# Run-time mask branch in the cross-attention score matmuls on the tensor engine, and a new hand-back signal for the output buffer

A Trainium2 kernel in raw Bass, reviewed for correctness before it was run.

## The reference

~~~python
import numpy as np
import jax
import jax.numpy as jnp
def _softmax(x, axis=-1):
    return jax.nn.softmax(x, axis=axis)
def _gelu(x):
    return jax.nn.gelu(x, approximate=True)
def _silu(x):
    return jax.nn.silu(x)
def _sigmoid(x):
    return jax.nn.sigmoid(x)
def _layernorm(x, axis=-1, eps=1e-05):
    m = jnp.mean(x, axis=axis, keepdims=True)
    v = jnp.var(x, axis=axis, keepdims=True)
    return (x - m) / jnp.sqrt(v + eps)
def _scatter_add(tgt, idx, src, axis=0):
    return tgt.at[idx].add(src)
def _segment_sum(src, seg, n):
    return jax.ops.segment_sum(src, seg, n)
kernel_name = 'mk_decoder_preln_d1_seqx_r8_dca355'
def setup_inputs(seed: int=0):
    np.random.seed(seed)
    _w = jnp.asarray
    def _rec_inputs():
        import jax
        import jax.numpy as jnp
        _rk = jax.random.key(seed)
        x = 7.22e-05 + 1 * jax.random.normal(jax.random.fold_in(_rk, 1), (8, 128, 256), jnp.float32)
        _lenS = 128 - jax.random.randint(jax.random.fold_in(_rk, 7), (8,), 0, max(1, 128 // 4) + 1, jnp.int32)
        _lenS2 = 128 - jax.random.randint(jax.random.fold_in(_rk, 8), (8,), 0, max(1, 128 // 4) + 1, jnp.int32)
        _ctx_2048P = jax.random.normal(jax.random.fold_in(_rk, 11), (8, 16, 256), jnp.float32)
        _ctx_2048c = jax.random.dirichlet(jax.random.fold_in(_rk, 511), 0.3 * jnp.ones((16,), jnp.float32), (8, 128))
        _ctx_2048t = jnp.einsum('bsk,bkd->bsd', _ctx_2048c, _ctx_2048P)
        _ctx_2048t = _ctx_2048t * jax.lax.rsqrt(jnp.mean(jnp.square(_ctx_2048t)) + 1e-12) * 0.953939
        ctx_2048 = 4.13588e-05 + 0.999923 * (_ctx_2048t + 0.3 * jax.random.normal(jax.random.fold_in(_rk, 611), (8, 128, 256), jnp.float32))
        _validS = jnp.arange(128)[None, :] < _lenS[:, None]
        _validS2 = jnp.arange(128)[None, :] < _lenS2[:, None]
        _causal = jnp.tril(jnp.ones((128, 128), dtype=bool))
        mask_1x1x2048x2048_if1 = jnp.where(jnp.ones((1, 1, 256, 256), dtype=bool), 1, 0).astype(jnp.int32)
        return (x, ctx_2048, mask_1x1x2048x2048_if1)
    x, ctx_2048, mask_1x1x2048x2048_if1 = _rec_inputs()
    def _L0_attn_setup():
        import jax, jax.numpy as jnp
        import numpy as np
        HIDDEN = 256
        NUM_HEADS = 32
        HEAD_DIM = 64
        NUM_KV = 8
        GROUP = NUM_HEADS // NUM_KV
        SCALE = HEAD_DIM ** (-0.5)
        ROPE_BASE = 10000.0
        def apply_rope(t):
            S, D = (t.shape[-2], t.shape[-1])
            inv_freq = 1.0 / ROPE_BASE ** (jnp.arange(0, D, 2, dtype=jnp.float32) / D)
            ang = jnp.arange(S, dtype=jnp.float32)[:, None] * inv_freq[None, :]
            cos, sin = (jnp.cos(ang), jnp.sin(ang))
            x1, x2 = (t[..., :D // 2], t[..., D // 2:])
            return jnp.concatenate([x1 * cos - x2 * sin, x2 * cos + x1 * sin], axis=-1)
        key = jax.random.key(seed)
        ks = jax.random.split(key, 10)
        B, S = (2, 256)
        s_in = HIDDEN ** (-0.5)
        s_o = (NUM_HEADS * HEAD_DIM) ** (-0.5)
        return {'x': jax.random.normal(ks[0], (B, S, HIDDEN), jnp.float32), 'Wq': jax.random.normal(ks[1], (NUM_HEADS * HEAD_DIM, HIDDEN), jnp.float32) * s_in, 'bq': jnp.zeros((NUM_HEADS * HEAD_DIM,), jnp.float32), 'Wk': jax.random.normal(ks[2], (NUM_KV * HEAD_DIM, HIDDEN), jnp.float32) * s_in, 'bk': jnp.zeros((NUM_KV * HEAD_DIM,), jnp.float32), 'Wv': jax.random.normal(ks[3], (NUM_KV * HEAD_DIM, HIDDEN), jnp.float32) * s_in, 'bv': jnp.zeros((NUM_KV * HEAD_DIM,), jnp.float32), 'Wo': jax.random.normal(ks[4], (HIDDEN, NUM_HEADS * HEAD_DIM), jnp.float32) * s_o, 'bo': jnp.zeros((HIDDEN,), jnp.float32), 'key_weights': jax.random.normal(ks[5], (NUM_HEADS,), jnp.float32)}
    _L0_attn_all = _L0_attn_setup()
    _L0_attn_in = {k: v for k, v in _L0_attn_all.items() if k in ('Wq', 'bq', 'Wk', 'bk', 'Wv', 'bv', 'Wo', 'bo', 'key_weights')}
    del _L0_attn_all
    def _L0_xattn_setup():
        import jax, jax.numpy as jnp
        import numpy as np
        import math
        CHANNELS = 128
        N_HEADS = 16
        K_CHANNELS = CHANNELS // N_HEADS
        ROPE_D = int(K_CHANNELS * 0.5)
        B, T = (4, 256)
        def apply_rope(x, d, base=10000.0):
            t = x.shape[2]
            theta = 1.0 / base ** (jnp.arange(0, d, 2, dtype=jnp.float32) / d)
            idx_theta = jnp.arange(t, dtype=jnp.float32)[:, None] * theta[None, :]
            idx_theta2 = jnp.concatenate([idx_theta, idx_theta], axis=-1)
            cos = jnp.cos(idx_theta2)[None, None, :, :]
            sin = jnp.sin(idx_theta2)[None, None, :, :]
            x_rope, x_pass = (x[..., :d], x[..., d:])
            d2 = d // 2
            neg_half = jnp.concatenate([-x_rope[..., d2:], x_rope[..., :d2]], axis=-1)
            x_rope = x_rope * cos + neg_half * sin
            return jnp.concatenate([x_rope, x_pass], axis=-1)
        key = jax.random.key(seed)
        ks = jax.random.split(key, 12)
        xavier = math.sqrt(6.0 / (CHANNELS + CHANNELS))
        inp = {'x': jax.random.normal(ks[0], (B, CHANNELS, T), dtype=jnp.float32), 'c': jax.random.normal(ks[1], (B, CHANNELS, T), dtype=jnp.float32), 'attn_mask': jnp.ones((1, 1, T, T), dtype=jnp.int32), 'wq': jax.random.uniform(ks[2], (CHANNELS, CHANNELS), jnp.float32, -xavier, xavier), 'bq': jnp.zeros((CHANNELS,), jnp.float32), 'wk': jax.random.uniform(ks[3], (CHANNELS, CHANNELS), jnp.float32, -xavier, xavier), 'bk': jnp.zeros((CHANNELS,), jnp.float32), 'wv': jax.random.uniform(ks[4], (CHANNELS, CHANNELS), jnp.float32, -xavier, xavier), 'bv': jnp.zeros((CHANNELS,), jnp.float32), 'wo': jax.random.normal(ks[5], (CHANNELS, CHANNELS), jnp.float32) * (1.0 / math.sqrt(CHANNELS)), 'bo': jnp.zeros((CHANNELS,), jnp.float32)}
        return inp
    _L0_xattn_all = _L0_xattn_setup()
    _L0_xattn_in = {k: v for k, v in _L0_xattn_all.items() if k in ('wq', 'bq', 'wk', 'bk', 'wv', 'bv', 'wo', 'bo')}
    del _L0_xattn_all
    def _L0_ffn_setup():
        import jax, jax.numpy as jnp
        import numpy as np
        D_MODEL = 256
        D_EXPERT = 1024
        EPS = 1e-08
        def ternary_quant(w):
            scale = jnp.mean(jnp.abs(w)) + EPS
            q = jnp.clip(jnp.round(w / scale), -1.0, 1.0) * scale
            return w + jax.lax.stop_gradient(q - w)
        key = jax.random.key(seed)
        k_x, k_up, k_gate, k_down = jax.random.split(key, 4)
        std_in = 1.0 / np.sqrt(D_MODEL)
        std_exp = 1.0 / np.sqrt(D_EXPERT)
        return {'x': jax.random.normal(k_x, (4, 256, D_MODEL), dtype=jnp.float32), 'W_up': jax.random.normal(k_up, (D_EXPERT, D_MODEL), dtype=jnp.float32) * std_in, 'W_gate': jax.random.normal(k_gate, (D_EXPERT, D_MODEL), dtype=jnp.float32) * std_in, 'W_down': jax.random.normal(k_down, (D_MODEL, D_EXPERT), dtype=jnp.float32) * std_exp}
    _L0_ffn_all = _L0_ffn_setup()
    _L0_ffn_in = {k: v for k, v in _L0_ffn_all.items() if k in ('W_up', 'W_gate', 'W_down')}
    del _L0_ffn_all
    return {'x': x, 'ctx_2048': ctx_2048, 'mask_1x1x2048x2048_if1': mask_1x1x2048x2048_if1, 'L0_attn_Wq': _L0_attn_in['Wq'], 'L0_attn_bq': _L0_attn_in['bq'], 'L0_attn_Wk': _L0_attn_in['Wk'], 'L0_attn_bk': _L0_attn_in['bk'], 'L0_attn_Wv': _L0_attn_in['Wv'], 'L0_attn_bv': _L0_attn_in['bv'], 'L0_attn_Wo': _L0_attn_in['Wo'], 'L0_attn_bo': _L0_attn_in['bo'], 'L0_attn_key_weights': _L0_attn_in['key_weights'], 'L0_xattn_wq': _L0_xattn_in['wq'], 'L0_xattn_bq': _L0_xattn_in['bq'], 'L0_xattn_wk': _L0_xattn_in['wk'], 'L0_xattn_bk': _L0_xattn_in['bk'], 'L0_xattn_wv': _L0_xattn_in['wv'], 'L0_xattn_bv': _L0_xattn_in['bv'], 'L0_xattn_wo': _L0_xattn_in['wo'], 'L0_xattn_bo': _L0_xattn_in['bo'], 'L0_ffn_W_up': _L0_ffn_in['W_up'], 'L0_ffn_W_gate': _L0_ffn_in['W_gate'], 'L0_ffn_W_down': _L0_ffn_in['W_down']}
def reference(x, ctx_2048, mask_1x1x2048x2048_if1, L0_attn_Wq, L0_attn_bq, L0_attn_Wk, L0_attn_bk, L0_attn_Wv, L0_attn_bv, L0_attn_Wo, L0_attn_bo, L0_attn_key_weights, L0_xattn_wq, L0_xattn_bq, L0_xattn_wk, L0_xattn_bk, L0_xattn_wv, L0_xattn_bv, L0_xattn_wo, L0_xattn_bo, L0_ffn_W_up, L0_ffn_W_gate, L0_ffn_W_down):
    import jax
    import jax.numpy as jnp
    def _L0_attn_ref(x, Wq, bq, Wk, bk, Wv, bv, Wo, bo, key_weights):
        import jax, jax.numpy as jnp
        import numpy as np
        HIDDEN = 256
        NUM_HEADS = 32
        HEAD_DIM = 64
        NUM_KV = 8
        GROUP = NUM_HEADS // NUM_KV
        SCALE = HEAD_DIM ** (-0.5)
        ROPE_BASE = 10000.0
        def apply_rope(t):
            S, D = (t.shape[-2], t.shape[-1])
            inv_freq = 1.0 / ROPE_BASE ** (jnp.arange(0, D, 2, dtype=jnp.float32) / D)
            ang = jnp.arange(S, dtype=jnp.float32)[:, None] * inv_freq[None, :]
            cos, sin = (jnp.cos(ang), jnp.sin(ang))
            x1, x2 = (t[..., :D // 2], t[..., D // 2:])
            return jnp.concatenate([x1 * cos - x2 * sin, x2 * cos + x1 * sin], axis=-1)
        B, S, _ = x.shape
        q = (x @ Wq.T + bq).reshape(B, S, NUM_HEADS, HEAD_DIM).transpose(0, 2, 1, 3)
        k = (x @ Wk.T + bk).reshape(B, S, NUM_KV, HEAD_DIM).transpose(0, 2, 1, 3)
        v = (x @ Wv.T + bv).reshape(B, S, NUM_KV, HEAD_DIM).transpose(0, 2, 1, 3)
        q = apply_rope(q)
        k = apply_rope(k)
        qg = q.reshape(B, NUM_KV, GROUP, S, HEAD_DIM)
        scores = jnp.einsum('bkgsd,bktd->bkgst', qg, k) * SCALE
        scores = scores * key_weights.reshape(1, NUM_KV, GROUP, 1, 1)
        causal = jnp.tril(jnp.ones((S, S), bool))
        scores = jnp.where(causal, scores, -jnp.inf)
        a = jax.nn.softmax(scores, axis=-1)
        o = jnp.einsum('bkgst,bktd->bkgsd', a, v)
        o = o.reshape(B, NUM_HEADS, S, HEAD_DIM).transpose(0, 2, 1, 3).reshape(B, S, NUM_HEADS * HEAD_DIM)
        return o @ Wo.T + bo
    def _L0_xattn_ref(x, c, attn_mask, wq, bq, wk, bk, wv, bv, wo, bo):
        import jax, jax.numpy as jnp
        import numpy as np
        import math
        CHANNELS = 128
        N_HEADS = 16
        K_CHANNELS = CHANNELS // N_HEADS
        ROPE_D = int(K_CHANNELS * 0.5)
        B, T = (4, 256)
        def apply_rope(x, d, base=10000.0):
            t = x.shape[2]
            theta = 1.0 / base ** (jnp.arange(0, d, 2, dtype=jnp.float32) / d)
            idx_theta = jnp.arange(t, dtype=jnp.float32)[:, None] * theta[None, :]
            idx_theta2 = jnp.concatenate([idx_theta, idx_theta], axis=-1)
            cos = jnp.cos(idx_theta2)[None, None, :, :]
            sin = jnp.sin(idx_theta2)[None, None, :, :]
            x_rope, x_pass = (x[..., :d], x[..., d:])
            d2 = d // 2
            neg_half = jnp.concatenate([-x_rope[..., d2:], x_rope[..., :d2]], axis=-1)
            x_rope = x_rope * cos + neg_half * sin
            return jnp.concatenate([x_rope, x_pass], axis=-1)
        b, _, t_t = x.shape
        t_s = c.shape[2]
        q = jnp.einsum('oi,bit->bot', wq, x) + bq[None, :, None]
        k = jnp.einsum('oi,bit->bot', wk, c) + bk[None, :, None]
        v = jnp.einsum('oi,bit->bot', wv, c) + bv[None, :, None]
        def split_heads(z, t):
            return z.reshape(b, N_HEADS, K_CHANNELS, t).transpose(0, 1, 3, 2)
        q = split_heads(q, t_t)
        k = split_heads(k, t_s)
        v = split_heads(v, t_s)
        q = apply_rope(q, ROPE_D)
        k = apply_rope(k, ROPE_D)
        scores = jnp.einsum('bhqc,bhkc->bhqk', q, k) / math.sqrt(K_CHANNELS)
        scores = jnp.where(attn_mask == 0, jnp.float32(-10000.0), scores)
        p_attn = jax.nn.softmax(scores, axis=-1)
        out = jnp.einsum('bhqk,bhkc->bhqc', p_attn, v)
        out = out.transpose(0, 1, 3, 2).reshape(b, CHANNELS, t_t)
        out = jnp.einsum('oi,bit->bot', wo, out) + bo[None, :, None]
        return out
    def _L0_ffn_ref(x, W_up, W_gate, W_down):
        import jax, jax.numpy as jnp
        import numpy as np
        D_MODEL = 256
        D_EXPERT = 1024
        EPS = 1e-08
        def ternary_quant(w):
            scale = jnp.mean(jnp.abs(w)) + EPS
            q = jnp.clip(jnp.round(w / scale), -1.0, 1.0) * scale
            return w + jax.lax.stop_gradient(q - w)
        wu = ternary_quant(W_up)
        wg = ternary_quant(W_gate)
        wd = ternary_quant(W_down)
        up = jnp.einsum('bsd,ed->bse', x, wu)
        gate = jnp.einsum('bsd,ed->bse', x, wg)
        hidden = jax.nn.silu(up) * gate
        return jnp.einsum('bse,de->bsd', hidden, wd)
    x = x + _L0_attn_ref(_layernorm(x, axis=-1), L0_attn_Wq, L0_attn_bq, L0_attn_Wk, L0_attn_bk, L0_attn_Wv, L0_attn_bv, L0_attn_Wo, L0_attn_bo, L0_attn_key_weights)
    x = x + _L0_xattn_ref(_layernorm(x, axis=-1), ctx_2048, mask_1x1x2048x2048_if1, L0_xattn_wq, L0_xattn_bq, L0_xattn_wk, L0_xattn_bk, L0_xattn_wv, L0_xattn_bv, L0_xattn_wo, L0_xattn_bo)
    x = x + _L0_ffn_ref(_layernorm(x, axis=-1), L0_ffn_W_up, L0_ffn_W_gate, L0_ffn_W_down)
    return x
_drawn_inputs = setup_inputs
def setup_inputs(seed=0):
    import zlib
    import numpy as np
    out = dict(_drawn_inputs(seed))
    spreads = {'L0_attn_bq': (0.0, 0.327),
     'L0_attn_bk': (0.0, 0.559),
     'L0_attn_bv': (0.0, 0.1),
     'L0_attn_bo': (0.0, 0.1),
     'L0_xattn_bq': (0.0, 0.303),
     'L0_xattn_bk': (0.0, 0.8),
     'L0_xattn_bv': (0.0, 0.1),
     'L0_xattn_bo': (0.0, 0.1)}
    factors = {}
    for name, (base, spread) in spreads.items():
        noise = np.random.default_rng([zlib.crc32(name.encode()), seed]).standard_normal(out[name].shape)
        drawn = base * np.exp(spread * noise) if base else spread * noise
        out[name] = jnp.asarray(drawn.astype(out[name].dtype))
    for name, factor in factors.items():
        out[name] = (out[name] * factor).astype(out[name].dtype)
    return out
~~~

## The kernel before

This version passed the check below.

Parts that the change does not touch are left out, as marked.

~~~python
from contextlib import ExitStack
import numpy as np
import concourse.bass as bass
from concourse import mybir
F32 = mybir.dt.float32
F16 = mybir.dt.float16
BF16 = mybir.dt.bfloat16
I32 = mybir.dt.int32
ALU = mybir.AluOpType
ACT = mybir.ActivationFunctionType
AX = mybir.AxisListType
B, S, D = 8, 128, 256
P = 128
KD = D // P
NH, NKV, HD = 32, 8, 64
GRP = NH // NKV
NPAIR = NKV // 2
XH, XC, XG = 16, 8, 4
XJ = XH // XG
T = D
TB = T // P
E = 1024
ET = E // P
BIG = 1.0e30
MROW, MSCALE = 24, 256.0
HS = 1.0 / 32
EPS_LN, EPS_Q = 1e-5, 1e-8
HUGE = 2.0 ** 100
# ... lines 29 to 37 left out
NQKV = (NH + 2 * NKV) * HD
R_K, R_V, R_Q = 0, NKV * HD, 2 * NKV * HD
R_BO, R_XBV, R_KW = NQKV, NQKV + D, NQKV + D + P
WROW = NQKV + D + P + NH
SELF_SIGNALS = dict(
    ln1=3, rstd1=1, xn1=1, xres=1, xnT_ps=1, xnT=1,
    qkv_ps=6, rope_mul=10, rope_sum=5, roped=5, hi=5, lo=5, kswap=1, v_sb=1,
    qkT_ps=6, qkT=6, s_ps=8, masked=32, expd=32, rsum=8, normed=8, pT_ps=8, pT=8, pv=8, oT=4, o_ps=1, x1=1)
REST_SIGNALS = dict(
    ln2=3, rstd2=1, xn2=1, xproj=3, xr_mul=4, xr_sum=2, xr_hi=2, xr_lo=2, xv=1, sel_ps=4, kst=2, qst=2, kz=4,
    nat_ps=16, xmax=16, mt=1, mt_ps=1, mrow=1, qaug=1, st_ps=16, xexp=16, xpv=16, oraw=4, bc_ps=4, bc=4, onorm=4,
    wo_ps=1, x2=1, ln3=3, rstd3=1, xn3=1, x3T_ps=1, x3h=1, x3l=1,
    ff_ps=4, ftanh=2, fact=2, fhid=2, fh=2, fl=2, dn_ps=1, outt=1)
CHUNKS = ["k", "v", "q0", "q1", "q2", "q3"]
ROPED = ["k", "q0", "q1", "q2", "q3"]
def self_order():
# ... lines 54 to 56 left out
    for g in range(NKV):
        o.append(("p", g))
        if g + 2 < NKV:
            o.append(("s", g + 2))
    return o + [("o", 0)]
def rest_order():
    o = [("ln2", 0), ("proj", 0), ("proj", 1), ("rope", 0), ("rope", 1), ("sel", 0), ("sel", 1), ("kz", 0)]
    o += [("nat", h) for h in range(XH)] + [("m", 0), ("st", 0), ("st", 1)]
    for h in range(XH):
        o.append(("pv", h))
        if h + 2 < XH:
            o.append(("st", h + 2))
        if h % XJ == 1 and h > XJ:
            o.append(("nrm", h // XJ - 1))
    return o + [("nrm", XG - 1), ("wo", 0), ("ln3", 0), ("t3", 0), ("ff", 0), ("ff", 1), ("down", 0)]
COST = {"ln": 1.0, "qkv": 3.0, "split": 0.5, "tr": 0.8, "s": 1.5, "p": 2.0, "o": 7.0,
        "ln2": 1.0, "proj": 1.0, "rope": 0.7, "sel": 0.5, "kz": 0.3, "nat": 0.6, "m": 1.0, "st": 0.6, "pv": 0.6,
        "nrm": 0.7, "wo": 2.0, "ln3": 1.0, "t3": 0.5, "ff": 2.5, "down": 2.0}
def merged(a, b):
    ta, tb = sum(COST[n] for n, _ in a), sum(COST[n] for n, _ in b)
    out, i, j, ca, cb = [], 0, 0, 0.0, 0.0
    while i < len(a) or j < len(b):
        hold = i < len(a) and a[i][0] == "o" and ("wo", 0) in b[j:]
        if j >= len(b) or (i < len(a) and not hold and ca / ta <= cb / tb):
            out.append(("self",) + a[i])
            ca += COST[a[i][0]]
            i += 1
        else:
            out.append(("rest",) + b[j])
            cb += COST[b[j][0]]
            j += 1
    return out
def build(nc, x, ctx, mask_n, mask_t, w_qkv, w_o, rows, cols, xw, xwo, w_up, w_gate, w_down, c32, c16, out):
    with ExitStack() as st:
        def sb(name, shape, dt=F32):
            return st.enter_context(nc.sbuf_tensor(name, shape, dt))
        def sem(name):
            return st.enter_context(nc.semaphore(name))
        k32 = sb("k32", [P, W32])
        k16 = sb("k16", [P, W16], F16)
        rowb = sb("rowb", [P, WROW])
        colb = sb("colb", [P, 5])
# ... lines 99 to 107 left out
        maskt = ffw[:, 0, 512:1024].bitcast(I32)
        nbn = sb("nbn", [P, TB, T], F16)
        nbt = sb("nbt", [P, TB, T], F16)
        bigi = sb("bigi", [P, 2, P], BF16)
        small = sb("small", [P, 32])
        flag = sb("flag", [P, 1], I32)
        half = sb("half", [P, 1])
        ones = sb("ones", [P, P])
        ident = k32[:, C32["ident"][0]:C32["ident"][1]]
        ident16 = k16[:, 0:P]
        def c(name):
            return k32[:, C32[name][0]:C32[name][1]]
        x_sb = sb("x_sb", [P, D])
        xres = sb("xres", [P, D])
# ... lines 122 to 136 left out
        pT = sb("pT", [P, 2, GRP * P])
        oT = sb("oT", [P, NPAIR, GRP, P])
        x1 = sb("x1", [P, D])
        ctx_sb = sb("ctx_sb", [P, D])
        xn2 = sb("xn2", [P, T])
        st2, mv2, rs2 = sb("st2", [P, 6]), sb("mv2", [P, 3]), sb("rs2", [P, 1])
        xr_a = sb("xr_a", [P, T])
        xr_b = sb("xr_b", [P, T])
        xr = sb("xr", [P, 2, T])
        xhl = sb("xhl", [P, 2, 2, T], F16)
        kst = sb("kst", [P, XG, T], F16)
        qst = sb("qst", [P, XG, T], F16)
        mrow = kst
        qaug = sb("qaug", [P, XG, T], F16)
        kz = sb("kz", [P, XG, XJ, T], F16)
        vaug = sb("vaug", [P, TB, XH, 32])
        xnm = sb("xnm", [P, XG, XJ, TB])
        mt = sb("mt", [P, TB, XG, P], F16)
        xpT = ffw[:, 0, 0:1024].rearrange("p (n m t) -> p n m t", n=2, m=TB)
        oraw = ffw[:, 0, 1024:2048].rearrange("p (g t) -> p g t", g=XG)
        bcs = ffw[:, 2, 0:512].rearrange("p (n t) -> p n t", n=2)
        x2 = ffw[:, 2, 512:768]
        xn3 = ffw[:, 2, 768:1024]
        st3, mv3, rs3 = sb("st3", [P, 6]), sb("mv3", [P, 3]), sb("rs3", [P, 1])
        x3 = ffw[:, 2, 1024:1280].bitcast(F16).rearrange("p (v k s) -> p v k s", v=2, k=KD)
        fe = ffw[:, 1, 0:1024].rearrange("p (f n) -> p f n", f=2)
        hid = ffw[:, 1, 1024:2048].bitcast(F16).rearrange("p (v e s) -> p v e s", v=2, e=ET)
        outt = ffw[:, 2, 1280:1536]
        PS = st.enter_context(nc.psum_tensor("PS", [P, 8, 512], F32))
        A = [PS[:, n, :] for n in range(4)]
        Bk = [PS[:, n, :] for n in range(4, 8)]
        sg = {n: sem(n) for n in (*SELF_SIGNALS, *REST_SIGNALS)}
        per = {**SELF_SIGNALS, **REST_SIGNALS}
        x_in, ctx_in, out_st = sem("x_in"), sem("ctx_in"), sem("out_st")
        d_const, d_row, d_wkv, d_wq, d_wo, d_x, d_mask = (sem(n) for n in ("d_const", "d_row", "d_wkv", "d_wq", "d_wo", "d_xw", "d_mask"))
        d_ffw = [sem(f"d_ffw{n}") for n in range(3)]
        tabs, rbs, zeroed, nbs, ffsum, totals, scales, terns, pool_set, flagged = (
            sem(n) for n in ("tabs", "rbs", "zeroed", "nbs", "ffsum", "totals", "scales", "terns", "pool_set", "flagged"))
        passed = sem("passed")
        def wait(eng, name, b, k):
            v = b * per[name] + k
            if not (type(v) is int and v <= 0):
                eng.wait_ge(sg[name], v)
        block = st.enter_context(nc.Block())
        def batches(eng, selfs, rests):
            for n, k in self_order():
                selfs[n](0, k)
            with eng.Fori(1, B) as i:
                for chain, n, k in merged(self_order(), rest_order()):
                    if chain == "self":
                        selfs[n](i, k)
                    else:
                        rests[n](i - 1, k)
            for n, k in rest_order():
                rests[n](B - 1, k)
        @block.sync
        def _(sp):
            sp.dma_start(x_sb[:], x[0]).then_inc(x_in, 16)
            sp.dma_start(k32[:], c32).then_inc(d_const, 16)
            sp.dma_start(wqkv[:, :, 0:2 * NKV * HD], w_qkv[:, :, 0:2 * NKV * HD]).then_inc(d_wkv, 16)
            sp.dma_start(wqkv[:, :, 2 * NKV * HD:], w_qkv[:, :, 2 * NKV * HD:]).then_inc(d_wq, 16)
            sp.dma_start(ctx_sb[:], ctx[0]).then_inc(ctx_in, 16)
            sp.dma_start(wo[:], w_o).then_inc(d_wo, 16)
            sp.wait_ge(sg["xn1"], 1)
            sp.wait_ge(sg["xres"], 1)
            sp.dma_start(x_sb[:], x[1]).then_inc(x_in, 16)
            def ahead(b):
                if not (type(b) is int and b == B - 1):
                    sp.wait_ge(sg["xn1"], b + 1)
                    sp.wait_ge(sg["xres"], b + 1)
                    src = x[b + 1] if type(b) is int else x[bass.ds(b + 1, 1)].rearrange("a p n -> (a p) n")
                    sp.dma_start(x_sb[:], src).then_inc(x_in, 16)
                sp.wait_ge(sg["xproj"], (b - 1) * 3 + 2)
                src = ctx[b] if type(b) is int else ctx[bass.ds(b, 1)].rearrange("a p n -> (a p) n")
                sp.dma_start(ctx_sb[:], src).then_inc(ctx_in, 16)
                store(b - 1)
            def store(b):
                sp.wait_ge(sg["outt"], b + 1)
                dst = out[b] if type(b) is int else out[bass.ds(b, 1)].rearrange("a p n -> (a p) n")
                sp.dma_start(dst, outt[:]).then_inc(out_st, 16)
            with sp.Fori(1, B - 1) as i:
                ahead(i)
            ahead(B - 1)
            store(B - 1)
            sp.wait_ge(out_st, 16 * B)
        @block.tensor
        def _(pe):
            mm = nc.tensor.matmul
            pe.wait_ge(zeroed, 1)
            pe.wait_ge(ffsum, 4)
            mm(Bk[0][:, 0:4], ones[:], small[:, 0:4], start=True, stop=True).then_inc(totals, 1)
            pe.wait_ge(d_const, 32)
            masked_any = {}
            def s_ln(b, _):
                wait(pe, "xn1", b, 1)
                if type(b) is not int:
                    wait(pe, "pT", b - 1, 8)
                for k in range(KD):
                    last = nc.tensor.transpose(A[2][:, k * P:(k + 1) * P], xn1[:, k * P:(k + 1) * P], ident)
                last.then_inc(sg["xnT_ps"], 1)
            def s_qkv(b, n):
                if n == 0:
                    wait(pe, "xnT", b, 1)
                    wait(pe, "x1", b - 1, 1) if type(b) is not int else None
                    pe.wait_ge(d_wkv, 16)
                if n == 1:
                    wait(pe, "masked", b, 0)
                if n == 2:
                    pe.wait_ge(d_wq, 16)
                if n >= 2:
                    if n == 3:
                        wait(pe, "v_sb", b, 1)
                    else:
                        wait(pe, "rope_mul", b, {2: 2, 4: 4, 5: 6}[n])
                for k in range(KD):
                    last = mm(A[n % 2], xnT[:, k, :], wqkv[:, k, n * 512:(n + 1) * 512], start=(k == 0), stop=(k == KD - 1))
                last.then_inc(sg["qkv_ps"], 1)
            def s_tr(b, n):
                if n < 2:
                    wait(pe, "kswap", b, 1)
                    src = [ks[:, g, v] for g in range(4 * n, 4 * n + 4) for v in range(2)]
                else:
                    wait(pe, "lo", b, n)
                    src = [qs[:, n % 2, h] for h in range(8)]
                wait(pe, "qkT", b, n) if n else wait(pe, "xnT", b, 1)
                dst = A[2].bitcast(F16)
                for m, a in enumerate(src):
                    last = nc.tensor.transpose(dst[:, m * P:(m + 1) * P], a.rearrange("p t d -> p (t d)"), ident16)
                last.then_inc(sg["qkT_ps"], 1)
            def s_s(b, g):
                wait(pe, "qkT", b, 3 + g // 2)
                if g >= 2:
                    wait(pe, "masked", b, 4 * (g - 1))
                elif g == 0:
                    wait(pe, "rope_mul", b, 10)
                for j in range(GRP):
                    for v in range(2):
                        last = mm(A[g % 2][:, j * P:(j + 1) * P], qT[:, GRP * g + j, :], kT[:, g, v, :],
                                  start=(v == 0), stop=(v == 1))
                last.then_inc(sg["s_ps"], 1)
            def s_p(b, g):
                wait(pe, "normed", b, g + 1)
                wait(pe, "pT", b, g) if g else wait(pe, "qkT", b, 6)
                for j in range(GRP):
                    last = nc.tensor.transpose(A[2][:, j * P:(j + 1) * P], ex[:, g % 2, j, :], ident)
# ... lines 282 to 287 left out
                e = g % 2
                mm(A[3][HD * e:HD * e + HD, :], v_sb[:, g * HD:(g + 1) * HD], pT[:, g % 2, :],
                   start=True, stop=True).then_inc(sg["pv"], 1)
            def s_o(b, _):
                pe.wait_ge(d_wo, 16)
                wait(pe, "oT", b, NPAIR)
                wait(pe, "masked", b, NH)
                for n in range(NPAIR * GRP):
                    last = mm(A[0][:, 0:D], oT[:, n // GRP, n % GRP, :], wo[:, n // GRP, n % GRP, :],
                              start=(n == 0), stop=(n == NPAIR * GRP - 1))
                last.then_inc(sg["o_ps"], 1)
            def r_ln2(b, _):
                pass
            def r_proj(b, n):
                if n == 0:
                    pe.wait_ge(d_x, 32)
                    pe.wait_ge(ctx_in, b * 16 + 16)
                    for m in range(2):
                        last = mm(Bk[1][:, m * T:(m + 1) * T], xw_sb[:, 2 + m, :], ctx_sb[:], start=True, stop=True)
                    last.then_inc(sg["xproj"], 1)
                    for m in range(TB):
                        last = mm(Bk[2][:, m * P:(m + 1) * P], ctx_sb[:, m * P:(m + 1) * P], xw_sb[:, 4, :], start=True, stop=True)
                    last.then_inc(sg["xproj"], 1)
                else:
                    wait(pe, "xn2", b, 1)
                    for m in range(2):
                        last = mm(Bk[0][:, m * T:(m + 1) * T], xw_sb[:, m, :], xn2[:], start=True, stop=True)
                    last.then_inc(sg["xproj"], 1)
            def r_sel(b, n):
                wait(pe, "xr_lo", b, n + 1)
                hi, lo = (("k_hi", "k_lo"), ("q_hi", "q_lo"))[n]
                for m in range(2):
                    if n == 1 and m == 0:
                        wait(pe, "xr_mul", b, 4)
                    if n == 1 and m == 1:
                        wait(pe, "xv", b, 1)
                    dst = (Bk[3], Bk[1], Bk[0], Bk[2])[2 * n + m]
                    for q in range(2):
                        hg = 2 * m + q
                        for v, name in enumerate((hi, lo)):
                            at = C16[name][0] + hg * P
                            last = mm(dst[:, q * T:(q + 1) * T], k16[:, at:at + P], xhl[:, n, v, :], start=(v == 0), stop=(v == 1))
                    last.then_inc(sg["sel_ps"], 1)
            def r_kz(b, _):
                pass
            def r_nat(b, h):
                if h == 0:
                    wait(pe, "kz", b, XJ)
                    wait(pe, "qst", b, 2)
                if h >= 2:
                    wait(pe, "xmax", b, h - 1)
                for m in range(TB):
                    dst = Bk[h % 2][:, m * T:(m + 1) * T]
                    last = mm(dst, qst[:, h // XJ, m * P:(m + 1) * P], kz[:, h // XJ, h % XJ, :], start=True, stop=True)
                last.then_inc(sg["nat_ps"], 1)
            def r_m(b, _):
                wait(pe, "mt", b, 1)
                dst = Bk[2].bitcast(F16)
                for hg in range(XG):
                    for m in range(TB):
                        last = nc.tensor.transpose(dst[:, hg * T + m * P:hg * T + (m + 1) * P], mt[:, m, hg, :], ident16)
                last.then_inc(sg["mt_ps"], 1)
            def r_st(b, h):
                if h == 0:
                    wait(pe, "qaug", b, 1)
                if h >= 2:
                    wait(pe, "xexp", b, h - 1)
                for m in range(TB):
                    dst = Bk[2 + h % 2][:, m * T:(m + 1) * T]
                    last = mm(dst, kz[:, h // XJ, h % XJ, m * P:(m + 1) * P], qaug[:, h // XJ, :], start=True, stop=True)
                last.then_inc(sg["st_ps"], 1)
            def r_pv(b, h):
                hg, j = h // XJ, h % XJ
                wait(pe, "xexp", b, h + 1)
                if h == 0:
                    wait(pe, "xmax", b, XH)
                if j == 0 and hg >= 2:
                    wait(pe, "bc", b, hg - 1)
                for m in range(TB):
                    last = mm(Bk[hg % 2][32 * j:32 * j + 32, 0:T], vaug[:, m, h, :], xpT[:, h % 2, m, :],
                              start=(m == 0), stop=(m == TB - 1))
                last.then_inc(sg["xpv"], 1)
            def r_nrm(b, hg):
                wait(pe, "oraw", b, hg + 1)
                mm(Bk[hg % 2][:, T:2 * T], c("selsum"), oraw[:, hg, :], start=True, stop=True).then_inc(sg["bc_ps"], 1)
            def r_wo(b, _):
                wait(pe, "onorm", b, XG)
                for hg in range(XG):
                    last = mm(Bk[0][:, 0:T], xwo_sb[:, hg, :], oraw[:, hg, :], start=(hg == 0), stop=(hg == XG - 1))
                last.then_inc(sg["wo_ps"], 1)
            def r_ln3(b, _):
                pass
            def r_t3(b, _):
                wait(pe, "xn3", b, 1)
                for k in range(KD):
                    last = nc.tensor.transpose(Bk[1][:, k * P:(k + 1) * P], xn3[:, k * P:(k + 1) * P], ident)
                last.then_inc(sg["x3T_ps"], 1)
            def r_ff(b, f):
                if f == 0:
                    wait(pe, "x3l", b, 1)
                    pe.wait_ge(terns, 3)
                for w in range(2):
                    dst = (Bk[0], Bk[2], Bk[3], Bk[1])[2 * f + w]
                    for e in range(ET // 2):
                        at = (f * (ET // 2) + e) * P
                        for m in range(2 * KD):
                            k, v = m // 2, m % 2
                            last = mm(dst[:, e * P:(e + 1) * P], tern[:, w, k * E + at:k * E + at + P], x3[:, v, k, :],
                                      start=(m == 0), stop=(m == 2 * KD - 1))
                    last.then_inc(sg["ff_ps"], 1)
            def r_down(b, _):
                wait(pe, "fl", b, 2)
                for e in range(ET):
                    for v in range(2):
                        last = mm(Bk[0][:, 0:D], hid[:, v, e, :], tern[:, 2, e * D:(e + 1) * D],
                                  start=(e == 0 and v == 0), stop=(e == ET - 1 and v == 1))
                last.then_inc(sg["dn_ps"], 1)
            batches(pe, dict(ln=s_ln, qkv=s_qkv, split=lambda b, n: None, tr=s_tr, s=s_s, p=s_p, o=s_o),
                    dict(ln2=r_ln2, proj=r_proj, rope=lambda b, n: None, sel=r_sel, kz=r_kz, nat=r_nat, m=r_m, st=r_st, pv=r_pv,
                         nrm=r_nrm, wo=r_wo, ln3=r_ln3, t3=r_t3, ff=r_ff, down=r_down))
        @block.vector
        def _(dve):
            v = nc.vector
            v.memset(ones[:], 1.0).then_inc(zeroed, 1)
            v.memset(half[:], -0.5).then_inc(pool_set, 1)
            def layernorm(b, src, stt, mv, rs, dst, n, ready):
                ln, rstd, xn = f"ln{n}", f"rstd{n}", f"xn{n}"
                ready()
                v.bn_stats(stt[:], src[:]).then_inc(sg[ln], 1)
                wait(dve, ln, b, 1)
                dve.sem_inc(passed, 1)
                v.bn_aggr(mv[:, 0:2], stt[:]).then_inc(sg[ln], 1)
                wait(dve, ln, b, 2)
                v.tensor_scalar(mv[:, 2:3], mv[:, 1:2], EPS_LN, None, ALU.add).then_inc(sg[ln], 1)
                wait(dve, rstd, b, 1)
                v.tensor_scalar(dst[:], src[:], mv[:, 0:1], rs[:], ALU.subtract, ALU.mult).then_inc(sg[xn], 1)
            def s_ln(b, _):
                layernorm(b, x_sb, st1, mv1, rs1, xn1, 1, lambda: dve.wait_ge(x_in, b * 16 + 16))
            def tables(r):
                if r == 0:
                    return (c("cos").rearrange("p (o d) -> p o d", o=1).to_broadcast([P, 8, HD]),
                            c("sin").rearrange("p (o d) -> p o d", o=1).to_broadcast([P, 8, HD]))
                return cq[:, 8 * (r - 1):8 * r, :], sq[:, 8 * (r - 1):8 * r, :]
            def rotate(r, src, dst):
                cos, sin = tables(r)
                yield v.tensor_tensor(dst.rearrange("p (h d) -> p h d", d=HD), src.rearrange("p (h d) -> p h d", d=HD), cos, ALU.mult)
                yield v.tensor_tensor(rot_b[:].rearrange("p (h t d) -> p h t d", t=2, d=HD // 2),
                                      src.rearrange("p (h t d) -> p h t d", t=2, d=HD // 2)[:, :, ::-1, :],
                                      sin.rearrange("p h (t d) -> p h t d", t=2), ALU.mult)
            def s_qkv(b, n):
                wait(dve, "qkv_ps", b, n + 1)
                if n == 1:
                    v.tensor_tensor(v_sb[:], A[1], rowb[:, R_V:R_V + 512], ALU.add).then_inc(sg["v_sb"], 1)
                    return
                r = max(0, n - 1)
                if r:
# ... lines 444 to 450 left out
            def s_split(b, r):
                wait(dve, "roped", b, r + 1)
                src = rot[:, r % 2, :].rearrange("p (h d) -> p h d", d=HD)
                dst = ks[:, :, 0] if r == 0 else qs[:, (r - 1) % 2]
                if r >= 3:
                    wait(dve, "qkT_ps", b, r)
                v.tensor_copy(dst[:, :, 0, :], src).then_inc(sg["hi"], 1)
                wait(dve, "hi", b, r + 1)
                v.tensor_tensor(dst[:, :, 1, :], src, dst[:, :, 0, :], ALU.subtract).then_inc(sg["lo"], 1)
                if r == 0:
                    wait(dve, "lo", b, 1)
                    v.tensor_copy(ks[:, :, 1], ks[:, :, 0, ::-1, :]).then_inc(sg["kswap"], 1)
            def s_s(b, g):
                wait(dve, "s_ps", b, g + 1)
                if g >= 2:
                    wait(dve, "expd", b, 4 * (g - 1))
                dve.sem_inc(passed, 1)
                for j in range(GRP):
                    h = GRP * g + j
                    v.tensor_tensor_reduce(out=sm[:, g % 2, j, :], in0=A[g % 2][:, j * P:(j + 1) * P], in1=c("causal"),
                                           scale=1.0, scalar=3.0e38, op0=ALU.add, op1=ALU.min,
                                           accum_out=nmax[:, h:h + 1]).then_inc(sg["masked"], 1)
            def s_p(b, g):
                wait(dve, "expd", b, GRP * (g + 1))
# ... lines 475 to 483 left out
            def r_rope(b, n):
                bank = (Bk[1], Bk[0])[n]
                bias = 2 * (1 - n)
                tab = ("xk_cos", "xk_sin") if n == 0 else ("xq_cos", "xq_sin")
                wait(dve, "xproj", b, (1, 3)[n])
                if n:
                    wait(dve, "xr_sum", b, 1)
                for m, dst in enumerate((xr_a, xr_b)):
                    v.scalar_tensor_tensor(out=dst[:], in0=bank[:, m * T:(m + 1) * T], scalar=colb[:, bias + m:bias + m + 1],
                                           in1=c(tab[m]), op0=ALU.add, op1=ALU.mult).then_inc(sg["xr_mul"], 1)
                wait(dve, "xr_mul", b, 2 * n + 2)
# ... lines 495 to 499 left out
                if n == 0:
                    wait(dve, "xproj", b, 2)
                    v.tensor_tensor(vaug[:, :, :, 0:XC], Bk[2][:, 0:TB * P].rearrange("p (m h c) -> p m h c", m=TB, c=XC),
                                    rowb[:, R_XBV:R_XBV + P].rearrange("p (o h c) -> p o h c", o=1, c=XC).to_broadcast([P, TB, XH, XC]),
                                    ALU.add).then_inc(sg["xv"], 1)
            def r_kz(b, _):
                wait(dve, "kst", b, 2)
                for j in range(XJ):
                    r = slice(32 * j, 32 * j + 32)
                    v.tensor_copy(kz[r, :, j, :], kst[r, :, :]).then_inc(sg["kz"], 1)
            def r_nat(b, h):
                wait(dve, "nat_ps", b, h + 1)
                v.tensor_reduce(xnm[:, h // XJ, h % XJ, :], Bk[h % 2].rearrange("p (m t) -> p m t", m=TB), AX.X,
                                ALU.min).then_inc(sg["xmax"], 1)
            def r_m(b, _):
                wait(dve, "xmax", b, XH)
                for m in range(TB):
                    last = v.tensor_scalar(mt[:, m, :, :].rearrange("p g (j r) -> p g j r", r=32)[:, :, :, MROW], xnm[:, :, :, m],
                                           -1.0 / MSCALE, None, ALU.mult)
                last.then_inc(sg["mt"], 1)
                wait(dve, "mrow", b, 1)
                v.tensor_tensor(qaug[:], qst[:], mrow[:], ALU.add).then_inc(sg["qaug"], 1)
            def r_nrm(b, hg):
                wait(dve, "bc_ps", b, hg + 1)
                if hg >= 2:
                    wait(dve, "onorm", b, hg - 1)
                v.reciprocal(bcs[:, hg % 2, :], Bk[hg % 2][:, T:2 * T]).then_inc(sg["bc"], 1)
            def r_wo(b, _):
                wait(dve, "wo_ps", b, 1)
                v.scalar_tensor_tensor(out=x2[:], in0=Bk[0][:, 0:T], scalar=colb[:, 4:5], in1=x1[:],
                                       op0=ALU.add, op1=ALU.add).then_inc(sg["x2"], 1)
            def r_ln3(b, _):
                layernorm(b, x2, st3, mv3, rs3, xn3, 3, lambda: wait(dve, "x2", b, 1))
            def r_t3(b, _):
                wait(dve, "x3h", b, 1)
                v.tensor_tensor(x3[:, 1], Bk[1][:, 0:D].rearrange("p (k s) -> p k s", k=KD), x3[:, 0], ALU.subtract).then_inc(sg["x3l"], 1)
            def r_ff(b, f):
                u, g = ((Bk[0], Bk[2]), (Bk[3], Bk[1]))[f]
                wait(dve, "ftanh", b, f + 1)
                v.scalar_tensor_tensor(out=fe[:, f, :], in0=fe[:, f, :], scalar=1.0, in1=u, op0=ALU.add, op1=ALU.mult).then_inc(sg["fact"], 1)
                wait(dve, "ff_ps", b, 2 * f + 2)
                wait(dve, "fact", b, f + 1)
                v.scalar_tensor_tensor(out=fe[:, f, :], in0=fe[:, f, :], scalar=HS, in1=g, op0=ALU.mult, op1=ALU.mult).then_inc(sg["fhid"], 1)
                wait(dve, "fh", b, f + 1)
                part = slice(f * (ET // 2), (f + 1) * (ET // 2))
                fh4 = fe[:, f, :].rearrange("p (e s) -> p e s", s=P)
                v.tensor_tensor(hid[:, 1, part, :], fh4, hid[:, 0, part, :], ALU.subtract).then_inc(sg["fl"], 1)
            def r_down(b, _):
                wait(dve, "dn_ps", b, 1)
                dve.wait_ge(out_st, b * 16)
                v.scalar_tensor_tensor(out=outt[:], in0=Bk[0][:, 0:D], scalar=small[:, 16:17], in1=x2[:],
                                       op0=ALU.mult, op1=ALU.add).then_inc(sg["outt"], 1)
            v.memset(mt[:], 0.0).then_inc(zeroed, 1)
            v.memset(kz[:], 0.0).then_inc(zeroed, 1)
            v.memset(vaug[:], 0.0).then_inc(zeroed, 1)
            dve.wait_ge(zeroed, 4)
            v.memset(vaug[:, :, :, XC:2 * XC], 1.0).then_inc(zeroed, 1)
            dve.wait_ge(zeroed, 5)
            dve.wait_ge(d_const, 32)
            dve.wait_ge(d_row, 32)
            kw = rowb[:, R_KW:R_KW + NH].rearrange("p (h o) -> p h o", o=1).to_broadcast([P, NH, HD])
            for dst, name in ((cq, "cos"), (sq, "sin")):
                tab = c(name).rearrange("p (o d) -> p o d", o=1).to_broadcast([P, NH, HD])
                v.scalar_tensor_tensor(out=dst[:], in0=tab, scalar=-float(HD) ** -0.5, in1=kw, op0=ALU.mult, op1=ALU.mult).then_inc(tabs, 1)
            dve.wait_ge(tabs, 2)
            n_rb = 0
            for r in range(5):
                at = R_K if r == 0 else R_Q + 512 * (r - 1)
                for ins in rotate(r, rowb[:, at:at + 512], rot[:, 0, :]):
                    ins.then_inc(rbs, 1)
                    n_rb += 1
                dve.wait_ge(rbs, n_rb)
                v.tensor_tensor(rowb[:, at:at + 512], rot[:, 0, :], rot_b[:], ALU.add).then_inc(rbs, 1)
                n_rb += 1
                dve.wait_ge(rbs, n_rb)
            dve.wait_ge(d_mask, 32)
            v.tensor_scalar(nbn[:].rearrange("p m t -> p (m t)"), maskn, 0.0, None, ALU.is_equal).then_inc(nbs, 1)
            v.tensor_scalar(nbt[:].rearrange("p m t -> p (m t)"), maskt, 0.0, None, ALU.is_equal).then_inc(nbs, 1)
            for m, s in enumerate((HUGE, -HUGE)):
                v.tensor_scalar(bigi[:, m, :], ident, s, None, ALU.mult).then_inc(nbs, 1)
            dve.wait_ge(nbs, 4)
            v.tensor_reduce(small[:, 3:4], nbn[:], AX.XY, ALU.max).then_inc(ffsum, 1)
            dve.wait_ge(nbs, 4)
            dve.wait_ge(totals, 1)
            v.tensor_scalar(small[:, 4:7], Bk[0][:, 0:3], 1.0 / (D * E), EPS_Q, ALU.mult, ALU.add).then_inc(scales, 1)
            v.tensor_copy(flag[:], Bk[0][:, 3:4]).then_inc(flagged, 1)
            dve.wait_ge(scales, 1)
            v.tensor_scalar(small[:, 8:11], small[:, 4:7], 0.5, None, ALU.mult).then_inc(scales, 1)
# ... lines 588 to 600 left out
            batches(dve, dict(ln=s_ln, qkv=s_qkv, split=s_split, tr=none, s=s_s, p=s_p, o=s_o),
                    dict(ln2=r_ln2, proj=none, rope=r_rope, sel=none, kz=r_kz, nat=r_nat, m=r_m, st=none, pv=none, nrm=r_nrm,
                         wo=r_wo, ln3=r_ln3, t3=r_t3, ff=r_ff, down=r_down))
        @block.scalar
        def _(act):
            a = nc.scalar
            act.dma_start(rowb[:], rows.to_broadcast([P, WROW])).then_inc(d_row, 16)
            act.dma_start(colb[:], cols).then_inc(d_row, 16)
            act.dma_start(k16[:], c16).then_inc(d_const, 16)
            act.dma_start(xw_sb[:], xw).then_inc(d_x, 16)
            act.dma_start(xwo_sb[:], xwo).then_inc(d_x, 16)
# ... lines 612 to 614 left out
            act.dma_start(maskt, mask_t).then_inc(d_mask, 16)
            act.wait_ge(nbs, 2)
            act.dma_start(ffw[:, 0, :], w_up).then_inc(d_ffw[0], 16)
            for n in (1, 2, 0):
# ... lines 619 to 624 left out
            def s_tr(b, n):
                wait(act, "qkT_ps", b, n + 1)
                dst = kT[:, 4 * n:4 * n + 4].rearrange("p g v s -> p (g v s)") if n < 2 else \
                    qT[:, 8 * (n - 2):8 * (n - 1)].rearrange("p h s -> p (h s)")
                a.copy(dst, A[2].bitcast(F16)).then_inc(sg["qkT"], 1)
            def s_s(b, g):
                if g >= 2:
                    wait(act, "pT_ps", b, g - 1)
                for j in range(GRP):
                    h = GRP * g + j
                    wait(act, "masked", b, h + 1)
                    a.activation(ex[:, g % 2, j, :], sm[:, g % 2, j, :], ACT.Exp, bias=nmax[:, h:h + 1], scale=-1.0,
                                 accum_out=ssum[:, h:h + 1]).then_inc(sg["expd"], 1)
# ... lines 638 to 645 left out
            def r_sel(b, n):
                for m in range(2):
                    wait(act, "sel_ps", b, 2 * n + m + 1)
                    bank = (Bk[3], Bk[1], Bk[0], Bk[2])[2 * n + m]
                    dst = (kst, qst)[n][:, 2 * m:2 * m + 2, :].rearrange("p g t -> p (g t)")
                    if n == 0:
                        a.activation(dst, bank, ACT.Identity, bias=c("kcol")).then_inc(sg["kst"], 1)
                    else:
                        a.copy(dst, bank).then_inc(sg["qst"], 1)
            def r_m(b, _):
                wait(act, "mt_ps", b, 1)
                a.copy(mrow[:].rearrange("p g t -> p (g t)"), Bk[2].bitcast(F16)).then_inc(sg["mrow"], 1)
            def r_st(b, h):
                wait(act, "st_ps", b, h + 1)
                if h >= 2:
                    wait(act, "xpv", b, h - 1)
                a.activation(ffw[:, 0, 512 * (h % 2):512 * (h % 2) + 512], Bk[2 + h % 2], ACT.Exp, scale=-1.0).then_inc(sg["xexp"], 1)
            def r_nrm(b, hg):
                wait(act, "xpv", b, XJ * (hg + 1))
                a.copy(oraw[:, hg, :], Bk[hg % 2][:, 0:T]).then_inc(sg["oraw"], 1)
            def r_t3(b, _):
# ... lines 667 to 677 left out
            batches(act, dict(ln=s_ln, qkv=none, split=none, tr=s_tr, s=s_s, p=s_p, o=none),
                    dict(ln2=none, proj=none, rope=none, sel=r_sel, kz=none, nat=none, m=r_m, st=r_st, pv=none, nrm=r_nrm,
                         wo=none, ln3=none, t3=r_t3, ff=r_ff, down=none))
        @block.gpsimd
        def _(pool):
# ... lines 683 to 687 left out
            def s_ln(b, _):
                pool.wait_ge(x_in, b * 16 + 16)
                if type(b) is not int:
                    wait(pool, "x1", b - 1, 1)
# ... lines 692 to 711 left out
def constants():
# ... lines 713 to 729 left out
    cosx, sinx = np.tile(cosx, (XH, 1)), np.tile(sinx, (XH, 1))
# ... lines 731 to 748 left out
def kernel(**inputs):
# ... lines 750 to 780 left out
    aps = {k: nc.dram_tensor(f"in_{k}", v.shape, mybir.dt.from_np(v.dtype), kind="ExternalInput").ap() for k, v in arrays.items()}
    out = nc.dram_tensor("out_0", (B, S, D), F32, kind="ExternalOutput").ap()
# ... lines 783 to 786 left out
~~~

## The change

The cross-attention mask now takes effect. The tensor engine loads a flag that says whether any mask entry is zero, and for each head it either runs the plain score products or a longer accumulation. That accumulation cancels a hidden score with plus and minus 2^100 and then adds the masked constant from `k16`. The output buffer is handed back to the vector engine through a new semaphore, `out_free`, which the sync engine raises once each store has landed.

~~~diff
--- before.py
+++ after.py
@@ -166,9 +166,9 @@
         A = [PS[:, n, :] for n in range(4)]
         Bk = [PS[:, n, :] for n in range(4, 8)]
         sg = {n: sem(n) for n in (*SELF_SIGNALS, *REST_SIGNALS)}
         per = {**SELF_SIGNALS, **REST_SIGNALS}
-        x_in, ctx_in, out_st = sem("x_in"), sem("ctx_in"), sem("out_st")
+        x_in, ctx_in, out_st, out_free = sem("x_in"), sem("ctx_in"), sem("out_st"), sem("out_free")
         d_const, d_row, d_wkv, d_wq, d_wo, d_x, d_mask = (sem(n) for n in ("d_const", "d_row", "d_wkv", "d_wq", "d_wo", "d_xw", "d_mask"))
         d_ffw = [sem(f"d_ffw{n}") for n in range(3)]
         tabs, rbs, zeroed, nbs, ffsum, totals, scales, terns, pool_set, flagged = (
             sem(n) for n in ("tabs", "rbs", "zeroed", "nbs", "ffsum", "totals", "scales", "terns", "pool_set", "flagged"))
@@ -190,8 +190,9 @@
             for n, k in rest_order():
                 rests[n](B - 1, k)
         @block.sync
         def _(sp):
+            sp.sem_inc(out_free, 1)
             sp.dma_start(x_sb[:], x[0]).then_inc(x_in, 16)
             sp.dma_start(k32[:], c32).then_inc(d_const, 16)
             sp.dma_start(wqkv[:, :, 0:2 * NKV * HD], w_qkv[:, :, 0:2 * NKV * HD]).then_inc(d_wkv, 16)
             sp.dma_start(wqkv[:, :, 2 * NKV * HD:], w_qkv[:, :, 2 * NKV * HD:]).then_inc(d_wq, 16)
@@ -213,21 +214,28 @@
             def store(b):
                 sp.wait_ge(sg["outt"], b + 1)
                 dst = out[b] if type(b) is int else out[bass.ds(b, 1)].rearrange("a p n -> (a p) n")
                 sp.dma_start(dst, outt[:]).then_inc(out_st, 16)
+                sp.wait_ge(out_st, b * 16 + 16)
+                sp.sem_inc(out_free, 1)
             with sp.Fori(1, B - 1) as i:
                 ahead(i)
             ahead(B - 1)
             store(B - 1)
-            sp.wait_ge(out_st, 16 * B)
         @block.tensor
         def _(pe):
             mm = nc.tensor.matmul
             pe.wait_ge(zeroed, 1)
             pe.wait_ge(ffsum, 4)
             mm(Bk[0][:, 0:4], ones[:], small[:, 0:4], start=True, stop=True).then_inc(totals, 1)
             pe.wait_ge(d_const, 32)
-            masked_any = {}
+            pe.wait_ge(flagged, 1)
+            any_masked = pe.value_load(flag[0:1, 0:1])
+            pe.wait_ge(nbs, 4)
+            def masked(dst, hidden, stop):
+                mm(dst, bigi[:, 0, :], hidden, start=False, stop=False)
+                mm(dst, bigi[:, 1, :], hidden, start=False, stop=False)
+                return mm(dst, k16[:, P:2 * P], hidden, start=False, stop=stop)
             def s_ln(b, _):
                 wait(pe, "xn1", b, 1)
                 if type(b) is not int:
                     wait(pe, "pT", b - 1, 8)
@@ -335,12 +343,19 @@
                     wait(pe, "kz", b, XJ)
                     wait(pe, "qst", b, 2)
                 if h >= 2:
                     wait(pe, "xmax", b, h - 1)
-                for m in range(TB):
-                    dst = Bk[h % 2][:, m * T:(m + 1) * T]
-                    last = mm(dst, qst[:, h // XJ, m * P:(m + 1) * P], kz[:, h // XJ, h % XJ, :], start=True, stop=True)
-                last.then_inc(sg["nat_ps"], 1)
+                def products(hide):
+                    for m in range(TB):
+                        dst = Bk[h % 2][:, m * T:(m + 1) * T]
+                        last = mm(dst, qst[:, h // XJ, m * P:(m + 1) * P], kz[:, h // XJ, h % XJ, :], start=True, stop=not hide)
+                        if hide:
+                            last = masked(dst, nbn[:, m, :], True)
+                    last.then_inc(sg["nat_ps"], 1)
+                with pe.If(any_masked):
+                    products(True)
+                with pe.Else():
+                    products(False)
             def r_m(b, _):
                 wait(pe, "mt", b, 1)
                 dst = Bk[2].bitcast(F16)
                 for hg in range(XG):
@@ -351,12 +366,23 @@
                 if h == 0:
                     wait(pe, "qaug", b, 1)
                 if h >= 2:
                     wait(pe, "xexp", b, h - 1)
-                for m in range(TB):
-                    dst = Bk[2 + h % 2][:, m * T:(m + 1) * T]
-                    last = mm(dst, kz[:, h // XJ, h % XJ, m * P:(m + 1) * P], qaug[:, h // XJ, :], start=True, stop=True)
-                last.then_inc(sg["st_ps"], 1)
+                def products(hide):
+                    for m in range(TB):
+                        dst = Bk[2 + h % 2][:, m * T:(m + 1) * T]
+                        k = kz[:, h // XJ, h % XJ, m * P:(m + 1) * P]
+                        if hide:
+                            mm(dst, k, qst[:, h // XJ, :], start=True, stop=False)
+                            masked(dst, nbt[:, m, :], False)
+                            last = mm(dst, k, mrow[:, h // XJ, :], start=False, stop=True)
+                        else:
+                            last = mm(dst, k, qaug[:, h // XJ, :], start=True, stop=True)
+                    last.then_inc(sg["st_ps"], 1)
+                with pe.If(any_masked):
+                    products(True)
+                with pe.Else():
+                    products(False)
             def r_pv(b, h):
                 hg, j = h // XJ, h % XJ
                 wait(pe, "xexp", b, h + 1)
                 if h == 0:
@@ -545,9 +571,9 @@
                 fh4 = fe[:, f, :].rearrange("p (e s) -> p e s", s=P)
                 v.tensor_tensor(hid[:, 1, part, :], fh4, hid[:, 0, part, :], ALU.subtract).then_inc(sg["fl"], 1)
             def r_down(b, _):
                 wait(dve, "dn_ps", b, 1)
-                dve.wait_ge(out_st, b * 16)
+                dve.wait_ge(out_free, b + 1)
                 v.scalar_tensor_tensor(out=outt[:], in0=Bk[0][:, 0:D], scalar=small[:, 16:17], in1=x2[:],
                                        op0=ALU.mult, op1=ALU.add).then_inc(sg["outt"], 1)
             v.memset(mt[:], 0.0).then_inc(zeroed, 1)
             v.memset(kz[:], 0.0).then_inc(zeroed, 1)
~~~

## The check

The check is the build for the chip, then a run in the instruction-level simulator with its race detector on. The run must end, and the outputs must be finite and agree with the reference within bounds. The ways it can end:

A. it passes
B. a data race: two accesses to the same memory (SBUF, PSUM or DRAM) that nothing orders, a PSUM bank conflict among them
C. a semaphore race: a wait that different increments can meet, or an increment or clear that is not ordered with a wait and can change what the wait sees
D. deadlock or hang: instructions wait on each other for ever, whether the build finds the cycle, the simulator stops, or the run times out
E. NaN or inf turns up in an output or on the way
F. wrong values: finite, but they differ from the reference by more than the check allows
G. a read of memory that was never written or still holds another tile's data, or an access out of bounds
H. the build refuses the kernel: no space, an operand or instruction that the hardware rules do not allow, or a check of the builder such as low-precision accumulation
I. the chip stops the program with an error

## The review, before the run

**Flag and its load.** DVE writes `flag` from `Bk[0][:, 3:4]` with `.then_inc(flagged, 1)`. PE runs `pe.wait_ge(flagged, 1)` before `value_load(flag[0:1, 0:1])`, so the read is of written, ordered memory. `small[:, 3:4]` is the maximum of `nbn` per partition, and the ones matmul sums it. The mask here is all ones, so the int32 flag is 0 and every trip takes `pe.Else()`.

**New start-up waits.** PE now blocks on `flagged` and on `nbs` 4. DVE reaches `flagged` after `totals`, which PE has already issued. `nbs` reaches 4 (two masks and two `bigi` halves) before DVE's own `ffsum` increment. No cycle appears.

**Else branch.** `r_nat` issues the same two matmuls per head into `Bk[h % 2]`, and `r_st` the same two into `Bk[2 + h % 2]` with `qaug`. The waits stay in front of the `If`. `nat_ps` and `st_ps` each rise once per head whichever branch runs, 16 per batch, as `REST_SIGNALS` states. PSUM hand-over through `xmax` and `xexp` is unchanged.

**Register life.** `any_masked` is loaded once, outside `Fori`, and read inside it and in the epilogue. Nothing rewrites it. The branch bodies contain no loop-index expression, so no cached register value is created on only one path.

**Masked branch, built but not run.** Shapes agree: `bigi[:, n, :]` is [128,128], `nbn[:, m, :]` is [128,256] and `dst` is [128,256] within one bank. Each group opens with `start=True` and ends with stop. The second half starts only after the first is complete, so clearing the bank's written-bits loses no open sum.

`mrow` is an alias of `kst`, and this branch reads both `qst` and `mrow` until head 15. ACT rewrites them for the next batch only after `sel_ps`. PE raises `sel_ps` after those matmuls in program order. The wait on `qaug` covers `mrow`, since DVE waits on `mrow` before it writes `qaug`.

The doubtful point is a bf16 stationary operand against an fp16 moving one. Both are 2-byte floats and neither is fp32, so a refusal seems unlikely, but no visible line proves the mix.

**`out_free` counts.** One increment comes at the start and one after each store. `r_down(b)` waits for b+1.
- Batch 0 needs 1, the initial credit.
- Batch 1 needs 2, after store 0.
- Batch 7 needs 8, which is the initial credit plus stores 0 to 6. Store 6 is in `ahead(7)`.

All increments come from SP in order, so no two sources compete for one wait. The DMA's read of `outt` is ordered by `out_st`, SP's wait, `sem_inc`, then DVE's wait.

**`out_st`.** `sp.wait_ge(out_st, b * 16 + 16)` follows its own DMA, and every earlier store has already been waited for. Only one store is in flight, so partial counts cannot mix. The removed final wait for 128 is the one `store(7)` makes: 7·16+16 = 128.

**Deadlock through the now blocking store.** In loop trip i, DVE's `r_down(i-1)` needs `store(i-2)`, inside `ahead(i-1)`. That call needs `xn1` ≥ i, `xres` ≥ i, `xproj` ≥ 3(i-2)+2 and `outt` ≥ i-1. All four come from trip i-1 or earlier. The x[i] load for trip i is at the head of that same `ahead`, except x[1], which is preloaded. The store adds only its DMA time.

**Resources.** About 94 named semaphores are in use, below the 256 that the Trainium skill's overview page gives per NeuronCore, of which some are reserved. Numerics on the executed path are unchanged.

The least trusted place is the run-time `pe.If(any_masked)` / `pe.Else()` pair together with the mixed-dtype matmuls in `masked`. Their risk is a refusal at build time.

Chances: A 82%, B 3%, C 3%, D 3%, E 1%, F 1%, G 1%, H 5%, I 1%.

Forecast: A.

## The result

The version passed the check.

## Which parts matter

Each of these was run through the same check:

- the change without its part at lines 355 to 549 (from `for m in range(TB):`) of the kernel before: passed the check

## Why

The version passes because the score matmuls that run are the old ones, and the new hand-back still orders each write of `outt` after the store before it. The new branch changes neither the counts of `nat_ps` and `st_ps` nor the order of accesses in those matmuls.

**Which branch runs.** The input mask is `jnp.where(jnp.ones((1, 1, 256, 256), dtype=bool), 1, 0)`, so no entry is zero. `ALU.is_equal` against 0.0 makes `nbn` zero, so `small[:, 3:4]`, its column of the `totals` product and `flag` are zero too. Every trip therefore takes `products(False)`, which issues the matmuls of the version before.

**Flag load.** DVE's copy into `flag` carries `.then_inc(flagged, 1)`, and PE waits for it before `pe.value_load(flag[0:1, 0:1])`. PE has already issued the `totals` matmul that DVE needs, so the wait closes no cycle. Without that wait, the load would be unordered with the copy (not run).

**Signals of the two branches.** `last.then_inc(sg["nat_ps"], 1)` stands after the `m` loop inside `products`, so either branch raises it once per head. That is 16 per batch, as `nat_ps=16` states; `st_ps` is built the same way. Had one branch lacked the increment, DVE's `wait(dve, "nat_ps", b, h + 1)` would hang on that branch. Had it stood inside the `m` loop, the count would run ahead and DVE could read a half-filled bank (neither run).

**Output buffer.** `r_down(b)` waits for `out_free` at b+1. The credit at the start gives 1 and each store adds 1, so batch 7 needs 1 + 7 = 8, reached after `store(6)`. In `store`, `sp.wait_ge(out_st, b * 16 + 16)` precedes `sp.sem_inc(out_free, 1)`. Only one store is in flight, so the count cannot be filled by another transfer. The Trainium skill's page "DMA: Bandwidth & Descriptors" says that only the full 16 means all the data has landed. `store(7)` waits for 128, which replaces the removed final wait.

Two slips would have broken this, neither of them run. Without the first `sp.sem_inc(out_free, 1)`, DVE in `r_down(0)` would wait ahead of its `outt` increment. SP in `store(0)` would wait on `outt` ahead of its `out_free` increment, and both would stand still. With `sem_inc` placed before the `out_st` wait, DVE could write `outt` while the store still read it.

**What the partial run shows.** Leaving out lines 355 to 549 restores the plain `r_st` and `dve.wait_ge(out_st, b * 16)`, and that also passes. So `out_free` is not what makes the kernel pass: the old wait already kept `outt` safe. The partial kernel would mask the `nat` products and not the `st` products, and the check does not notice. This fits a mask branch that never executes.

**What is not settled.** The build accepted the masked branch, with bf16 `bigi` against fp16 `nbn` and `nbt`. Its values are not run. On paper, adding 2^100 swamps a score and subtracting it leaves zero, after which the `k16[:, P:2 * P]` product supplies the constant. That constant is in lines left out. Whether the race detector looks at a branch not taken is not shown.

## On a chip

The pass leaves open the whole masked branch on a chip, since no input here reaches it; this rests on the code and the input mask. Its groups rely on the written-bits rule of the Trainium skill's page "PSUM — Partial Sum Buffer": each half opens with `start=True` only after the other half of the bank is finished, which agrees with the rule but is not run. The time that the run-time branches and the blocking store cost is not shown.

## The review in hindsight

The forecast was right. Two steps decided it: "The mask here is all ones, so the int32 flag is 0 and every trip takes `pe.Else()`", and the count that each signal rises "once per head whichever branch runs". The `out_free` count, the paragraph on the blocking store and the one on the start-up waits covered the remaining risk of a hang.

The place given the least trust, the branch pair with mixed dtypes, was a fair choice. The build accepted it, so the doubt about a refusal is closed; the simulator did not execute the mixed-dtype matmuls.

One gap is real but did not affect the letter. For the masked branch the review checked shapes, start and stop flags and the reuse of `mrow` and `qst`, but never worked through the ±2^100 arithmetic or the sign of the added constant. It also did not note that `dve.wait_ge(out_st, b * 16)` was already enough, since `store(b)` waits for `outt` at b+1. The version before and the partial run both pass with that wait.

## What to carry to other kernels

When a change adds a run-time branch, first work out from the inputs which side executes: a pass says little about the other side's values. Then check that both sides raise every semaphore the same number of times. When a buffer's hand-back moves to a new semaphore, count the initial credit and each increment against the wait of every batch, and check that the increment comes after the wait for the store's full count. A run that leaves out half of a feature and still passes is a sign that the check does not exercise the feature.
